# A change to a kernel

A Trainium2 kernel in raw Bass for eight cores. Each change is traced through the code before it is run; then its result is given, and at the end why.

## The inputs

From the reference program:

~~~python
kernel_name = 'mk_adaln_d2_jaxref_r8_90e687'
~~~

The reference program's inputs, by name, type and shape, before any split over the cores:

~~~text
L0_attn_X: float32 [16, 512, 128]
L0_attn_W_q: float32 [128, 256]
L0_attn_W_k: float32 [128, 256]
L0_attn_W_v: float32 [128, 256]
L0_attn_W_o: float32 [256, 128]
L0_attn_lambda_q1: float32 [8, 16]
L0_attn_lambda_k1: float32 [8, 16]
L0_attn_lambda_q2: float32 [8, 16]
L0_attn_lambda_k2: float32 [8, 16]
L0_attn_rms_scale: float32 [32]
L0_ffn_m1: float32 [128, 64]
L0_ffn_m2: float32 [64, 8, 64]
L0_ffn_mb: float32 [8, 64]
L0_ffn_w1: float32 [128, 8, 64]
L0_ffn_w2: float32 [64, 8, 128]
L0_ffn_b2: float32 [128]
L0_c: float32 [16, 128]
L0_wmod: float32 [128, 768]
L1_attn_W_qkv: float32 [128, 3072]
L1_attn_W_out: float32 [1024, 128]
L1_ffn_wqkv: float32 [2, 128, 1536]
L1_ffn_q_scale: float32 [2, 64]
L1_ffn_k_scale: float32 [2, 64]
L1_ffn_wo: float32 [2, 512, 128]
L1_ffn_ln_g: float32 [2, 128]
L1_ffn_ln_b: float32 [2, 128]
L1_ffn_w1: float32 [2, 128, 682]
L1_ffn_b1: float32 [2, 682]
L1_ffn_w2: float32 [2, 341, 128]
L1_ffn_b2: float32 [2, 128]
L1_c: float32 [16, 128]
L1_wmod: float32 [128, 768]
~~~

## The kernel

This version passes the check below. Parts that the changes do not touch are left out, as marked.

~~~python
from contextlib import ExitStack
import numpy as np
import concourse.bass as bass
from concourse import mybir
from concourse.alu_op_type import AluOpType as ALU
ACT = mybir.ActivationFunctionType
AX = mybir.AxisListType
F32 = mybir.dt.float32
BF16 = mybir.dt.bfloat16
I32 = mybir.dt.int32
CORES = 8
P = 128
B_ALL, N, D = 16, 512, 128
B = B_ALL // CORES
NT = N // P
EPS = 1e-5
NEG = -1e30
H0, DH0 = 8, 16
LAMBDA_INIT = 0.8
FB, FX, FL = 8, 64, 64
H1, DH1 = 16, 64
DEPTH, HW, DHW, WIN = 2, 8, 64, 64
INNER = HW * DHW
HID = int(D * 4 * 2 / 3)
QK_SCALE = 8.0
NEWTON = 3
RSQRT = 1 + 3 * NEWTON
GUESS = float(0x5F3759DF)
CH = [min(P, HID - c * P) for c in range(-(-HID // P))]
NC = len(CH)
HEADS = 8
EXTRA = 65
PROB_SLOTS, TURN_SLOTS, BLANK_SLOTS = 4, 4, 4
TURN_LAG_QK = {False: 3, True: 6}
NORM_LAG = 5
TURN_LAG, MIX_LAG, END_LAG = 2, 4, 5
PAIR_LAG = 2
BEHIND = 65.0
ATT_BASE, ATT_COL = 0.3, 1.5 / 512
def host_tables():
# ... lines 41 to 47 left out
    half = np.arange(0, DHW, 2, dtype=f)
# ... lines 49 to 53 left out
    halves = lambda c, s_: (np.concatenate([c, c], 1).astype(f), np.concatenate([s_, -s_], 1).astype(f))
# ... lines 55 to 65 left out
    halves2 = np.tile(np.concatenate([tri, tri2, low, high], 1), (2, 1))
# ... lines 67 to 75 left out
class Signal:
    def __init__(self, ctx, nc, name, *per):
        self.sem, self.per = ctx.enter_context(nc.semaphore(name)), per
    def at(self, n, r=0):
        assert 1 <= n <= self.per[r], (n, r, self.per)
        return sum(self.per[:r]) + n
class Shape:
    def __init__(self, parts, local, out):
        self.parts, self.local, self.out = parts, local, out
        self.chains = HEADS * parts
        self.cells = []
        self.order = [1, 2, 3, 0] if local else list(range(NT))
        for qt in self.order:
            n = self.keys(qt)[1]
            m = min(4, N // n)
            self.cells += [(qt, c, m) for c in range(0, self.chains, m)]
        self.pairs = [(qt, p) for qt in self.order for p in range(self.chains // 2)]
        self.group = 4 * parts
        self.groups = NT * HEADS // 4
    def keys(self, qt):
        if self.local:
            return (0, P) if qt == 0 else (P * qt - WIN, P + WIN)
        return 0, P * (qt + 1)
    def tile(self, c):
        return c // 8 if self.parts == 2 else c // 2
    def blocks(self, i):
        qt, c0, m = self.cells[i]
        if self.local and qt:
            return [(c0 + u, 2 * P * u + P * e, qt - 1 + e) for u in range(m) for e in range(2)]
        n = self.keys(qt)[1]
        return [(c0 + u, n * u + P * kt, kt) for u in range(m) for kt in range(qt + 1)]
    def probs_at(self, i, u):
        qt = self.cells[i][0]
        n = self.keys(qt)[1]
        at = 2 * P * u + WIN if self.local and qt else n * u
        return slice(at, at + n)
    def pair(self, i, u):
        qt, c0, _ = self.cells[i]
        return self.pairs.index((qt, (c0 + u) // 2))
    def last_cell(self, pair):
        return max(i for i, (_, _, m) in enumerate(self.cells) for u in range(m) if self.pair(i, u) == pair)
    def group_of(self, i):
        qt, c0, _ = self.cells[i]
        return self.order.index(qt) * 2 + c0 // self.group
    def first(self, i):
        return self.cells[i][1] % self.group == 0
    def last(self, i):
        return (self.cells[i][1] + self.cells[i][2]) % self.group == 0
class Pairs:
    def __init__(self, pairs):
        self.pairs = pairs
        self.kinds = [[(3, 0)], [(2, 0), (0, 3 * P)], [(1, 0)]]
        self.cells = [(p, kind) for p in range(pairs) for kind in range(3)]
    def items(self, i):
        return [(qt, at, P * (qt + 1)) for qt, at in self.kinds[self.cells[i][1]]]
    def blocks(self, i):
        return [(qt, at + P * kt, kt) for qt, at, _ in self.items(i) for kt in range(qt + 1)]
    def last(self, i):
        return self.cells[i][1] == 2
FULL0 = Shape(2, False, 2 * DH0)
PAIR1 = Pairs(HEADS // 2)
LOCAL = Shape(1, True, DHW)
ROUNDS = [FULL0, PAIR1, PAIR1, LOCAL, LOCAL]
def attention_steps(A, weight=1.0):
    steps = [("att", ATT_BASE + ATT_COL * A.cells[i][2] * A.keys(A.cells[i][0])[1]) for i in range(len(A.cells))] + [("att", 0.8)] * END_LAG
    return [(name, weight * w) for name, w in steps]
def pair_steps(A):
    return [("att", 2.6)] * len(A.cells) + [("att", 0.8)] * PAIR_LAG
def proj_steps(local):
    return max(12, 8 + TURN_LAG_QK[local])
def stream_steps():
    steps = [("mod", 2)] * 4 + [("norm", 7), ("turn", 2.72), ("proj", 9.504), ("proj", 7.92)] + attention_steps(FULL0)
# ... lines 148 to 158 left out
STEPS = stream_steps()
def plan():
    ends = []
    for s in range(B):
        at = BEHIND * s
        for name, w in STEPS:
            ends.append((at + w / 2, s, name))
            at += w
    return [(s, name) for _, s, name in sorted(ends, key=lambda e: e[0])]
PLAN = plan()
def weave(streams):
    for s, name in PLAN:
        got = next(streams[s])
        assert got == name, (got, name)
def adaln_kernel(nc, a, out):
    with ExitStack() as ctx:
        def sb(name, shape, dt=F32):
            return ctx.enter_context(nc.sbuf_tensor(name, shape, dt))
        def signal(name, *per):
            return Signal(ctx, nc, name, *(per or (1,)))
        ps = ctx.enter_context(nc.psum_tensor("ps", [P, 8, N], F32))
        ident, identb, shift = sb("ident", [P, P]), sb("identb", [P, P], BF16), sb("shift", [P, 2 * P])
# ... lines 181 to 204 left out
        turns = sb("turns", [P, DEPTH, 4, NT, DHW])
        wqkv, wow = sb("wqkv", [P, DEPTH, 3 * INNER]), sb("wow", [P, DEPTH, 4, D])
        gw1, gw2 = sb("gw1", [P, DEPTH, 2 * HID]), sb("gw2", [P, DEPTH, NC, D])
        class Stream:
            def __init__(self, s):
# ... lines 210 to 219 left out
                self.turn = sb(n("turn"), [P, TURN_SLOTS, N])
                self.probs = sb(n("probs"), [P, PROB_SLOTS, N])
                self.o = sb(n("o"), [P, NT, N])
                self.rr = sb(n("rr"), [P, 2, 8])
                self.sums = sb(n("sums"), [P, HEADS // 2, NT, 2])
                self.st, self.mv = sb(n("st"), [P, NT, 2, 6]), sb(n("mv"), [P, NT, 2])
# ... lines 226 to 229 left out
                self.rot = [(self.o if u < NT else self.probs)[:, u % NT, :] for u in range(2 * NT)]
                self.sq = self.blank[:, :, :, :].rearrange("p (s c) e n -> p s (c e n)", s=2)
                self.spread = self.blank[:, 0:2, :, :].rearrange("p s e n -> p (s e n)")
                self.parts = self.hT[:, :].rearrange("p (u d) -> p u d", u=2)
                self.oT = self.q
                self.lrT = self.k[0:FL + 1, 0, :]
                self.eq, self.mask, self.hid0 = (self.probs[:, i, :] for i in range(3))
                self.aT = self.q
                self.gel, self.hid = self.q[:, 0:NC, :], self.k[:, 0:NC, :]
                pairs = [0 if A is PAIR1 else len(A.pairs) for A in ROUNDS]
                cells = [len(A.cells) for A in ROUNDS]
                banks = [len(A.cells) * (2 if A is PAIR1 else 1) for A in ROUNDS]
                self.x_loaded = signal(n("x_loaded"), 16)
                self.stored = signal(n("stored"), 16)
                self.stat = signal(n("stat"), 4, 4, 4, 4, 8, 8)
                self.aggr = signal(n("aggr"), *[4] * 6)
                self.var_eps = signal(n("var_eps"), *[1] * 6)
                self.rstd_done = signal(n("rstd_done"), *[1] * 6)
                self.xhat = signal(n("xhat"), 4, 4, 4, 4, 8, 8)
                self.turned = signal(n("turned"), 1, 1, 1, 0, 1, 1)
                self.h_ready = signal(n("h_ready"), 1, 1, 1, 0, 1, 1)
                self.proj = signal(n("proj"), 6, 12, 12, 12, 12)
                self.v_ready = signal(n("v_ready"), 2, 4, 4, 4, 4)
                self.q0_ready = signal(n("q0_ready"), 2)
                self.k0_ready = signal(n("k0_ready"), 2)
                self.prod = signal(n("prod"), 0, 16, 16, 16, 16)
                self.rotated = signal(n("rotated"), 0, 16, 16, 16, 16)
                self.turned_qk = signal(n("turned_qk"), 0, 8, 8, 8, 8)
                self.qk_ready = signal(n("qk_ready"), 0, 8, 8, 8, 8)
                self.v_ones = signal(n("v_ones"), 1, 1)
                self.squared = signal(n("squared"), 8, 8)
                self.ss = signal(n("ss"), 8, 8)
                self.ss_kept = signal(n("ss_kept"), *[1] * 4)
                self.rn_step = signal(n("rn_step"), *[RSQRT] * 4)
                self.normed = signal(n("normed"), 8, 8)
                self.blanked = signal(n("blanked"), *pairs)
                self.scores = signal(n("scores"), *banks)
                self.maxed = signal(n("maxed"), *banks)
                self.exped = signal(n("exped"), *banks)
                self.turned_p = signal(n("turned_p"), *banks)
                self.copied = signal(n("copied"), *cells)
                self.mixed = signal(n("mixed"), *cells)
                self.inverse = signal(n("inverse"), *[A.pairs if A is PAIR1 else A.groups * A.parts for A in ROUNDS])
                self.spread_done = signal(n("spread_done"), *[A.pairs if A is PAIR1 else 0 for A in ROUNDS])
                self.copied1 = signal(n("copied1"), *[len(A.cells) if A is PAIR1 else 0 for A in ROUNDS])
                self.o_ready = signal(n("o_ready"), *[A.pairs if A is PAIR1 else A.groups for A in ROUNDS])
                self.o_joined = signal(n("o_joined"), FULL0.groups)
                self.edged = signal(n("edged"), 1, 1)
                self.o_squared = signal(n("o_squared"))
                self.o_ss = signal(n("o_ss"))
                self.o_ms = signal(n("o_ms"))
                self.rms_step = signal(n("rms_step"), RSQRT)
                self.o_scaled = signal(n("o_scaled"))
                self.o_turned = signal(n("o_turned"), 2, 0, 0, 4, 4)
                self.oT_act = signal(n("oT_act"), 1, 0, 0, 2, 2)
                self.oT_dve = signal(n("oT_dve"), 1, 0, 0, 2, 2)
                self.out = signal(n("out"), *[1] * 5)
# ... lines 287 to 310 left out
            def bank(self, n):
                return ps[:, self.base + n, :]
            def tiles(self, n):
                return self.bank(n).rearrange("p (t d) -> p t d", t=NT)
# ... lines 315 to 331 left out
        loaded = {part: ctx.enter_context(nc.semaphore("loaded_" + part)) for part in loads}
        s_const, s_silu, s_modc, s_mod, s_gate, s_lam, s_masks, s_wo0, s_turns = (ctx.enter_context(nc.semaphore("s_" + w)) for w in (
            "const", "silu", "modc", "mod", "gate", "lam", "masks", "wo0", "turns"))
        CONSTS = 6 + 2 * B
        GATED = 3 + 4
        block = ctx.enter_context(nc.Block())
        def wait_loaded(eng, part):
            eng.wait_ge(loaded[part], 16 * len(loads[part]))
        def issue(eng, part):
            for dst, src in loads[part]:
                eng.dma_start(dst, src).then_inc(loaded[part], 16)
        @block.sync
        def _(sp):
# ... lines 345 to 356 left out
        def pe_norm_turn(pe, st, n, xhats, bank):
            pe.wait_ge(st.xhat.sem, st.xhat.at(xhats, n))
            for t in range(NT):
                ins = pe.transpose(st.bank(bank)[:, t * P:(t + 1) * P], st.tmp[:, t, :], ident[:, :])
            ins.then_inc(st.turned.sem, 1)
        def pe_scores(pe, st, A, r, i):
# ... lines 363 to 365 left out
            if i >= 2:
                pe.wait_ge(st.exped.sem, st.exped.at(i - 1, r))
            pe.wait_ge(st.blanked.sem, st.blanked.at(A.pair(i, m - 1) + 1, r))
            mask = band[:, P + WIN - n:] if A.local else causal
            w = mask.shape[1]
            for u in range(m):
                pe.matmul(bank[:, u * n:(u + 1) * n], st.blank[:, A.pair(i, u) % BLANK_SLOTS, (c0 + u) % 2, :], st.k[:, A.tile(c0 + u), k0:k0 + n], start=True, stop=False)
                ins = pe.matmul(bank[:, (u + 1) * n - w:(u + 1) * n], identb[:, :], mask, start=False, stop=True)
            ins.then_inc(st.scores.sem, 1)
        def pe_turn(pe, st, A, r, i):
            pe.wait_ge(st.exped.sem, st.exped.at(i + 1, r))
            if i >= 1:
                pe.wait_ge(st.copied.sem, st.copied.at(i, r))
            for b, (_, at, _) in enumerate(A.blocks(i)):
                ins = pe.transpose(st.bank(2)[:, b * P:(b + 1) * P], st.probs[:, i % PROB_SLOTS, at:at + P], ident[:, :])
            ins.then_inc(st.turned_p.sem, 1)
        def pe_mix(pe, st, A, r, i, v):
            w = A.out + 1
            if i == 0:
                pe.wait_ge(st.v_ones.sem, st.v_ones.at(1, min(r, 1)))
            pe.wait_ge(st.copied.sem, st.copied.at(i + 1, r))
            if A.first(i) and i:
                pe.wait_ge(st.o_ready.sem, st.o_ready.at(A.group_of(i), r))
            blocks = A.blocks(i)
            for b, (c, _, kt) in enumerate(blocks):
# ... lines 391 to 394 left out
        def pe_attention(pe, st, A, r, v):
            for i in range(len(A.cells) + END_LAG):
                if i < len(A.cells):
                    pe_scores(pe, st, A, r, i)
                if 0 <= i - MIX_LAG < len(A.cells):
                    pe_mix(pe, st, A, r, i - MIX_LAG, v)
                if 0 <= i - TURN_LAG < len(A.cells):
                    pe_turn(pe, st, A, r, i - TURN_LAG)
                yield "att"
        def pe_pair_scores(pe, st, A, r, k):
            pair, first = A.cells[k][0], 2 * k
            if k >= 2:
                pe.wait_ge(st.copied1.sem, st.copied1.at(k - 1, r))
            if k >= 1:
                pe.wait_ge(st.copied.sem, st.copied.at(k, r))
            for qt, at, n in A.items(k):
                for e in range(2):
                    half = slice(64 * e, 64 * e + 64)
                    pe.matmul(st.bank((first + e) % 3)[:, at:at + n], st.q[half, pair, qt * P:(qt + 1) * P], st.k[half, pair, 0:n], start=True, stop=False)
                for h in range(2):
                    for e in range(2):
                        half, to = slice(64 * e, 64 * e + 64), at + n - P + WIN * h
                        ins = pe.matmul(st.bank((first + e) % 3)[:, to:to + WIN], picks[h][half, :], steps[h][half, :], start=False, stop=(h == 1))
                        if h and qt == A.items(k)[-1][0]:
                            ins.then_inc(st.scores.sem, 1)
        def pe_pair_turn(pe, st, A, r, k):
            for e in range(2):
                pe.wait_ge(st.exped.sem, st.exped.at(2 * k + e + 1, r))
                for _, at, _ in A.blocks(k):
                    to = at + 2 * P * e if A.last(k) else at
                    ins = pe.transpose(st.bank((2 * k + (0 if A.last(k) else e)) % 3)[:, to:to + P], st.probs[:, 2 * (k % 2) + e, at:at + P], ident[:, :])
                if e or not A.last(k):
                    ins.then_inc(st.turned_p.sem, 1)
        def pe_pair_spread(pe, st, A, r, k):
            pe.wait_ge(st.spread_done.sem, st.spread_done.at(A.cells[k][0] + 1, r))
            for qt in range(NT):
                ins = pe.transpose(st.bank((2 * k + 1) % 3)[:, qt * P:(qt + 1) * P], st.spread[:, qt * P:(qt + 1) * P], ident[:, :])
            ins.then_inc(st.turned_p.sem, 1)
        def pe_pair_mix(pe, st, A, r, k):
            pair = A.cells[k][0]
            pe.wait_ge(st.copied.sem, st.copied.at(k + 1, r))
            if not A.last(k):
                pe.wait_ge(st.copied1.sem, st.copied1.at(k + 1, r))
            if pair and k % 3 == 0:
                pe.wait_ge(st.o_ready.sem, st.o_ready.at(pair, r))
            for qt, at, kt in A.blocks(k):
                for e in range(2):
                    part = st.turn[:, 2 * (k % 2), at + 2 * P * e:at + 2 * P * e + P] if A.last(k) else st.turn[:, 2 * (k % 2) + e, at:at + P]
                    ins = pe.matmul(st.bank(3)[64 * e:64 * e + 64, qt * P:(qt + 1) * P], st.v1[:, kt, 2 * pair + e, 0:DH1], part, start=(kt == 0), stop=(kt == qt))
            ins.then_inc(st.mixed.sem, 1)
        def pe_pair_attention(pe, st, A, r):
            pe.wait_ge(st.qk_ready.sem, st.qk_ready.at(8, r))
            pe.wait_ge(st.v_ready.sem, st.v_ready.at(4, r))
            for k in range(len(A.cells) + PAIR_LAG):
                if k >= 2 and A.last(k - 2):
                    pe_pair_spread(pe, st, A, r, k - 2)
                if 0 <= k - 1 < len(A.cells):
                    pe_pair_turn(pe, st, A, r, k - 1)
                if k >= PAIR_LAG:
                    pe_pair_mix(pe, st, A, r, k - PAIR_LAG)
                if k < len(A.cells):
                    pe_pair_scores(pe, st, A, r, k)
                yield "att"
        def pe_pair_out(pe, st, A, r, wo):
            pe.wait_ge(st.o_ready.sem, st.o_ready.at(A.pairs, r))
            for qt in range(NT):
                for f in range(A.pairs):
                    ins = pe.matmul(st.bank(0)[:, qt * P:(qt + 1) * P], st.oT[:, f, qt * P:(qt + 1) * P], wo[:, f, :], start=(f == 0), stop=(f == A.pairs - 1))
            ins.then_inc(st.out.sem, 1)
            yield "out"
        def pe_flip_out(pe, st, A, r, wo):
# ... lines 466 to 470 left out
            yield "flip"
            pe.wait_ge(st.oT_act.sem, st.oT_act.at(blocks // 2, r))
            pe.wait_ge(st.oT_dve.sem, st.oT_dve.at(blocks // 2, r))
            for qt in range(NT):
                for f in range(blocks):
# ... lines 476 to 499 left out
        def pe_mod_rows(pe):
            for b in range(B):
                for n, (l, seg) in enumerate(((0, 2), (0, 5), (1, 2), (1, 5), (1, 3), (1, 4))):
                    to = ps[:, 5 + b, n * D:(n + 1) * D] if n < 4 else ps[:, 7, (2 * b + n - 4) * D:(2 * b + n - 3) * D]
                    ins = pe.matmul(to, cT[:, l, b:b + 1].to_broadcast([P, P]), wmod[l][:, seg * D:(seg + 1) * D], start=True, stop=True)
            ins.then_inc(s_mod, 1)
        def pe_stream(pe, st):
# ... lines 507 to 584 left out
            for l in range(DEPTH):
# ... lines 586 to 600 left out
                yield from pe_attention(pe, st, LOCAL, r, st.v1)
                pe.wait_ge(st.o_ready.sem, st.o_ready.at(LOCAL.groups, r))
                yield from pe_flip_out(pe, st, LOCAL, r, wow[:, l])
                pe.wait_ge(st.y_att.sem, st.y_att.at(1, l))
# ... lines 605 to 629 left out
        def _(pe):
            wait_loaded(pe, "first")
            pe.wait_ge(s_silu, 4)
            for l in range(2):
                for n, seg in enumerate((0, 1, 3, 4)):
                    ins = pe.matmul(ps[:, 4, (4 * l + n) * B:(4 * l + n + 1) * B], wmod[l][:, seg * D:(seg + 1) * D], cT[:, l, :], start=True, stop=True)
            ins.then_inc(s_modc, 1)
            pe.wait_ge(s_const, CONSTS)
            weave([pe_stream(pe, st) for st in streams])
        def act_norm_end(act, st, n, bank, scale, bias):
            act.wait_ge(st.turned.sem, st.turned.at(1, n))
            act.activation(st.hT[:, :], st.bank(bank), ACT.Identity, bias=bias, scale=scale).then_inc(st.h_ready.sem, 1)
        def act_attention(act, st, A, r):
            for i in range(len(A.cells) + END_LAG):
                t = i - TURN_LAG
                if 0 <= t < len(A.cells):
                    act.wait_ge(st.turned_p.sem, st.turned_p.at(t + 1, r))
                    if t >= TURN_SLOTS:
                        act.wait_ge(st.mixed.sem, st.mixed.at(t - TURN_SLOTS + 1, r))
                    n = P * len(A.blocks(t))
                    act.copy(st.turn[:, t % TURN_SLOTS, 0:n], st.bank(2)[:, 0:n]).then_inc(st.copied.sem, 1)
                if i < len(A.cells):
                    qt, c0, m = A.cells[i]
                    n = A.keys(qt)[1]
                    act.wait_ge(st.maxed.sem, st.maxed.at(i + 1, r))
                    if i >= PROB_SLOTS:
                        act.wait_ge(st.turned_p.sem, st.turned_p.at(i - PROB_SLOTS + 1, r))
                    if A.local and i == 0:
                        act.wait_ge(st.edged.sem, st.edged.at(1, r - 3))
                    for u in range(m):
                        col = A.chains * qt + c0 + u
                        ins = act.activation(st.probs[:, i % PROB_SLOTS, A.probs_at(i, u)], st.bank(i % 2)[:, u * n:(u + 1) * n], ACT.Exp, bias=st.nm[:, col:col + 1])
                    ins.then_inc(st.exped.sem, 1)
                yield "att"
        def act_pair_attention(act, st, A, r):
            for k in range(len(A.cells) + PAIR_LAG):
                t = k - 1
                if 0 <= t < len(A.cells):
                    pair = A.cells[t][0]
                    if t >= 2:
                        act.wait_ge(st.turned_p.sem, st.turned_p.at(2 * t - (3 if A.last(t - 2) else 2), r))
                    for e in range(2):
                        act.wait_ge(st.maxed.sem, st.maxed.at(2 * t + e + 1, r))
                        for qt, at, n in A.items(t):
                            col = 2 * (NT * pair + qt) + e
                            ins = act.activation(st.probs[:, 2 * (t % 2) + e, at:at + n], st.bank((2 * t + e) % 3)[:, at:at + n], ACT.Exp,
                                                 bias=st.nm[:, col:col + 1], accum_out=st.sums[:, pair, qt, e:e + 1])
                        ins.then_inc(st.exped.sem, 1)
                    act.wait_ge(st.turned_p.sem, st.turned_p.at(2 * t + 1, r))
                    if t >= 2:
                        act.wait_ge(st.mixed.sem, st.mixed.at(t - 1, r))
                    act.copy(st.turn[:, 2 * (t % 2), :], st.bank(2 * t % 3)).then_inc(st.copied.sem, 1)
                yield "att"
        def act_flip(act, st, A, r):
            for f in range(0, HEADS * A.out // P, 2):
                act.wait_ge(st.o_turned.sem, st.o_turned.at(f + 1, r))
                act.copy(st.oT[:, f, :], st.bank(f)).then_inc(st.oT_act.sem, 1)
            yield "flip"
            yield "out"
        def act_project(act, st, r, local):
            for n in range(proj_steps(local)):
                if local and n < 8:
                    act.wait_ge(st.proj.sem, st.proj.at(n + 1, r))
                    if n >= 2:
                        act.wait_ge(st.ss.sem, st.ss.at(n - 1, r - 3))
                    act.activation(st.sq[:, n % 2, :], st.bank(n % 3), ACT.Square).then_inc(st.squared.sem, 1)
                if 8 <= n < 12:
                    act.wait_ge(st.proj.sem, st.proj.at(n + 1, r))
                    act.copy(st.v1[:, n - 8, :, 0:DH1], st.bank(n % 3).rearrange("p (h d) -> p h d", d=DH1)).then_inc(st.v_ready.sem, 1)
                u = n - TURN_LAG_QK[local]
                if 0 <= u < 8:
                    act.wait_ge(st.turned_qk.sem, st.turned_qk.at(u + 1, r))
                    act.copy((st.k if u < NT else st.q)[:, :, u % NT * P:(u % NT + 1) * P], st.bank(3).rearrange("p (f n) -> p f n", n=P)).then_inc(st.qk_ready.sem, 1)
                yield "proj"
        def act_stream(act, st):
# ... lines 705 to 721 left out
            act.wait_ge(st.o_joined.sem, st.o_joined.at(FULL0.groups))
            act.activation(st.probs[:, 0:2, :].rearrange("p s (t n) -> p (s t) n", n=256), st.o[:, :, 0:256], ACT.Square).then_inc(st.o_squared.sem, 1)
            yield "rms"
            yield "scale"
# ... lines 726 to 729 left out
            act.wait_ge(st.f_low.sem, st.f_low.at(1))
            act.copy(st.lrT[0:FL, :], st.bank(0)[0:FL, :]).then_inc(st.f_lowc.sem, 1)
            act.copy(st.lrT[FL:FL + 1, :], one[FL:FL + 1, :].to_broadcast([1, N])).then_inc(st.f_lowc.sem, 1)
            yield "low"
            for t in range(NT):
# ... lines 735 to 737 left out
                act.wait_ge(st.f_turned.sem, st.f_turned.at(t + 1))
                act.copy(st.aT[:, :, t * P:(t + 1) * P], st.bank(2).rearrange("p (j n) -> p j n", j=4)).then_inc(st.f_aT.sem, 1)
                yield "lift"
            yield "ffn"
# ... lines 742 to 751 left out
            for l in range(DEPTH):
                r = 3 + l
                act.wait_ge(st.y_turned.sem, st.y_turned.at(1, l))
                act.copy(st.hT[0:64, :], st.bank(2)[0:64, :]).then_inc(st.y_shift.sem, 1)
                act.copy(st.hT[64:128, 1:N], st.bank(2)[64:128, 0:N - 1]).then_inc(st.y_shift.sem, 1)
                act.copy(st.hT[64:128, 0:1], zero[64:128, :]).then_inc(st.y_shift.sem, 1)
                yield "shift"
                yield from act_project(act, st, r, True)
# ... lines 760 to 772 left out
        def _(act):
            wait_loaded(act, "first")
            act.activation(cE[:, :, :], cT[:, :, :], ACT.Exp, scale=-1.0).then_inc(s_silu, 1)
            act.wait_ge(s_lam, 3)
            act.activation(lamd[:, :, :], lamd[:, :, :], ACT.Exp).then_inc(s_lam, 1)
            act.wait_ge(s_const, CONSTS)
            weave([act_stream(act, st) for st in streams])
        def pool_rstd(pool, st, n):
            pool.wait_ge(st.aggr.sem, st.aggr.at(4, n))
            pool.tensor_tensor(st.var[:, :], st.mv[:, :, 1], epsc[:, :].to_broadcast([P, NT]), ALU.add).then_inc(st.var_eps.sem, 1)
            pool.wait_ge(st.var_eps.sem, st.var_eps.at(1, n))
            pool.tensor_tensor(st.rstd[:, :], st.var[:, :], mhalf[:, :].to_broadcast([P, NT]), ALU.pow).then_inc(st.rstd_done.sem, 1)
        def pool_attention(pool, st, A, r):
            def blank(p):
                qt, pair = A.pairs[p]
                if p >= BLANK_SLOTS:
                    pool.wait_ge(st.scores.sem, st.scores.at(A.last_cell(p - BLANK_SLOTS) + 1, r))
                if r:
                    pool.wait_ge(st.qk_ready.sem, st.qk_ready.at(NT + qt + 1, r))
                keep = parts8[:, 2 * (pair % 4):2 * (pair % 4) + 2] if A.parts == 2 else heads2
                pool.tensor_tensor(st.blank[:, p % BLANK_SLOTS, :, :], st.q[:, A.tile(2 * pair), qt * P:(qt + 1) * P].unsqueeze(1).to_broadcast([P, 2, P]),
                                   keep.unsqueeze(2).to_broadcast([P, 2, P]), ALU.mult).then_inc(st.blanked.sem, 1)
            done = 0
            for i in range(len(A.cells) + END_LAG):
# ... lines 797 to 799 left out
                if A.local and i == 0:
                    pool.wait_ge(st.turned_qk.sem, st.turned_qk.at(8, r))
                    pool.memset(st.probs[:, :, :].rearrange("p s (u n) -> p s u n", u=2)[:, :, :, 0:WIN], 0.0).then_inc(st.edged.sem, 1)
                g = i - END_LAG
                if A.parts == 2 and g >= 0 and A.last(g):
                    qt, g = A.cells[g][0], A.group_of(g)
                    pool.wait_ge(st.o_ready.sem, st.o_ready.at(g + 1, r))
                    both = st.parts[:, g % 2, :].rearrange("p (h s d) -> p h s d", s=2, d=A.out)
                    to = st.o[:, qt, g % 2 * P:(g % 2 + 1) * P].rearrange("p (h d) -> p h d", d=A.out)
                    pool.tensor_tensor(to, both[:, :, 0], both[:, :, 1], ALU.add).then_inc(st.o_joined.sem, 1)
                yield "att"
        def pool_pair_attention(pool, st, A, r):
            for k in range(len(A.cells) + PAIR_LAG):
                if 0 <= k - 1 < len(A.cells) and A.last(k - 1):
                    pair = A.cells[k - 1][0]
                    if pair:
                        pool.wait_ge(st.turned_p.sem, st.turned_p.at(2 * (k - 3), r))
                    pool.wait_ge(st.inverse.sem, st.inverse.at(pair + 1, r))
                    pool.tensor_copy(st.spread.rearrange("p (w d) -> p w d", d=DH1), st.sums[:, pair, :, :].rearrange("p t e -> p (t e)").unsqueeze(2).to_broadcast([P, 2 * NT, DH1])).then_inc(st.spread_done.sem, 1)
                yield "att"
        def pool_project(pool, st, r, local):
            for n in range(proj_steps(local)):
                if n < 8:
                    pool.wait_ge(st.prod.sem, st.prod.at(2 * n + 2, r))
                    pairs = lambda w, e: w.rearrange("p (h two i) -> p h two i", two=2, i=DHW // 2)[:, :, e, :] if local else w.rearrange("p (n two) -> p n two", two=2)[:, :, e]
                    for e in range(2):
                        pool.tensor_tensor(pairs(st.rot[n], e), pairs(st.prods[n % 2][:, 0, :], e), pairs(st.prods[n % 2][:, 1, :], 1 - e), ALU.add).then_inc(st.rotated.sem, 1)
                yield "proj"
        def pool_stream(pool, st):
# ... lines 829 to 892 left out
        def dve_stats(dve, st, n, src, moved=None):
            for t in range(NT):
                if moved is None:
                    dve.bn_stats(st.st[:, t, 0, :], src[:, t, :]).then_inc(st.stat.sem, 1)
                else:
                    dve.bn_stats(st.st[:, t, 0, :], src[:, t, 0:64]).then_inc(st.stat.sem, 1)
                    dve.bn_stats(st.st[:, t, 1, :], moved[:, t, :]).then_inc(st.stat.sem, 1)
            dve.wait_ge(st.stat.sem, st.stat.at(4 if moved is None else 8, n))
            dve.tensor_copy(idle[:, 0:1], mhalf[:, 0:1])
            for t in range(NT):
                dve.bn_aggr(st.mv[:, t, :], st.st[:, t, 0, :] if moved is None else st.st[:, t, :, :]).then_inc(st.aggr.sem, 1)
        def dve_xhat(dve, st, n, src, moved=None):
            dve.wait_ge(st.rstd_done.sem, st.rstd_done.at(1, n))
            halves = ((slice(0, D), src),) if moved is None else ((slice(0, 64), src[:, :, 0:64]), (slice(64, D), moved))
            for t in range(NT):
                for part, w in halves:
                    dve.tensor_scalar(st.tmp[:, t, part], w[:, t, :], st.mv[:, t, 0:1], st.rstd[:, t:t + 1], ALU.subtract, ALU.mult).then_inc(st.xhat.sem, 1)
        def dve_rsqrt(dve, step, r, x, y, t):
            dve.tensor_scalar(y.bitcast(I32), x.bitcast(I32), -0.5, GUESS, ALU.mult, ALU.add).then_inc(step.sem, 1)
            for n in range(NEWTON):
                dve.wait_ge(step.sem, step.at(3 * n + 1, r))
                dve.scalar_tensor_tensor(t, x, -0.5, y, ALU.mult, ALU.mult).then_inc(step.sem, 1)
                dve.wait_ge(step.sem, step.at(3 * n + 2, r))
                dve.tensor_tensor(t, t, y, ALU.mult).then_inc(step.sem, 1)
                dve.wait_ge(step.sem, step.at(3 * n + 3, r))
                dve.scalar_tensor_tensor(y, t, 1.5, y, ALU.add, ALU.mult).then_inc(step.sem, 1)
        def dve_attention(dve, st, A, r):
            for i in range(len(A.cells) + END_LAG):
                e = i - END_LAG
                if e >= 0 and A.last(e):
                    dve_over_sums(dve, st, A, r, e)
                if i < len(A.cells):
                    qt, c0, m = A.cells[i]
                    n = A.keys(qt)[1]
                    col = A.chains * qt + c0
                    dve.wait_ge(st.scores.sem, st.scores.at(i + 1, r))
                    dve.tensor_reduce(st.nm[:, col:col + m], st.bank(i % 2)[:, 0:m * n].rearrange("p (m n) -> p m n", n=n), AX.X, ALU.max, negate=True).then_inc(st.maxed.sem, 1)
                yield "att"
        def dve_over_sums(dve, st, A, r, i):
# ... lines 932 to 936 left out
            dve.wait_ge(st.mixed.sem, st.mixed.at(i + 1, r))
            dve.reciprocal(inv, sums[:, :, A.out]).then_inc(st.inverse.sem, 1)
            dve.wait_ge(st.inverse.sem, st.inverse.at(A.parts * g + 1, r))
            if A.parts == 2:
                second = inv.rearrange("p (h s) -> p h s", s=2)[:, :, 1]
                dve.tensor_tensor(second, second, neglam[:, g % 2 * 4:g % 2 * 4 + 4], ALU.mult).then_inc(st.inverse.sem, 1)
                dve.wait_ge(st.inverse.sem, st.inverse.at(2 * g + 2, r))
                to = st.parts[:, g % 2, :].rearrange("p (c d) -> p c d", d=A.out)
                if g >= 2:
                    dve.wait_ge(st.o_joined.sem, st.o_joined.at(g - 1))
            dve.tensor_tensor(to, sums[:, :, 0:A.out], inv.unsqueeze(2).to_broadcast([P, A.group, A.out]), ALU.mult).then_inc(st.o_ready.sem, 1)
        def dve_pair_attention(dve, st, A, r):
            for k in range(len(A.cells) + PAIR_LAG):
                if k >= 2 and A.last(k - 2):
                    dve.wait_ge(st.turned_p.sem, st.turned_p.at(2 * k - 2, r))
                    dve.tensor_copy(st.turn[:, 2 * (k % 2) + 1, :], st.bank((2 * k - 3) % 3)).then_inc(st.copied1.sem, 1)
                t = k - 1
                if 0 <= t < len(A.cells) and A.last(t):
                    sums = st.sums[:, A.cells[t][0], :, :]
                    dve.wait_ge(st.exped.sem, st.exped.at(2 * t + 2, r))
                    dve.reciprocal(sums, sums).then_inc(st.inverse.sem, 1)
                elif 0 <= t < len(A.cells):
                    dve.wait_ge(st.turned_p.sem, st.turned_p.at(2 * t + 2, r))
                    if t >= 2:
                        dve.wait_ge(st.mixed.sem, st.mixed.at(t - 1, r))
                    dve.tensor_copy(st.turn[:, 2 * (t % 2) + 1, :], st.bank((2 * t + 1) % 3)).then_inc(st.copied1.sem, 1)
                if k >= 2 and A.last(k - 2):
                    pair = A.cells[k - 2][0]
                    dve.wait_ge(st.mixed.sem, st.mixed.at(k - 1, r))
                    dve.wait_ge(st.copied1.sem, st.copied1.at(k - 1, r))
                    dve.tensor_tensor(st.oT[:, pair, :], st.bank(3), st.turn[:, 2 * (k % 2) + 1, :], ALU.mult).then_inc(st.o_ready.sem, 1)
                if k < len(A.cells):
                    pair = A.cells[k][0]
                    for e in range(2):
                        dve.wait_ge(st.scores.sem, st.scores.at(2 * k + e + 1, r))
                        for qt, at, n in A.items(k):
                            col = 2 * (NT * pair + qt) + e
                            ins = dve.tensor_reduce(st.nm[:, col:col + 1], st.bank((2 * k + e) % 3)[:, at:at + n], AX.X, ALU.max, negate=True)
                        ins.then_inc(st.maxed.sem, 1)
                yield "att"
        def dve_flip(dve, st, A, r):
            for f in range(1, HEADS * A.out // P, 2):
                dve.wait_ge(st.o_turned.sem, st.o_turned.at(f + 1, r))
                dve.tensor_copy(st.oT[:, f, :], st.bank(f)).then_inc(st.oT_dve.sem, 1)
            yield "flip"
        def dve_gated(dve, st, n, bank, row):
            dve.tensor_tensor(st.tmp[:, :, :], st.tiles(bank), modb[:, st.s, row:row + 1, :].to_broadcast([P, NT, D]), ALU.mult).then_inc(st.gated.sem, 1)
            dve.wait_ge(st.gated.sem, st.gated.at(1, n))
            dve.tensor_tensor(st.x[:, :, :], st.x[:, :, :], st.tmp[:, :, :], ALU.add).then_inc(st.x_ready.sem, 1)
        def dve_project(dve, st, r, local):
            by_heads = lambda w: w.rearrange("p (h d) -> p h d", d=DHW)
            for n in range(proj_steps(local)):
# ... lines 989 to 991 left out
                if n < 8:
# ... lines 993 to 999 left out
                    for e in range(2):
                        table = turns[:, r - 3, 2 * w + e, t, :] if local else rope[:, e, t, :]
                        dve.scalar_tensor_tensor(by_heads(st.prods[n % 2][:, e, :]), by_heads(st.bank(n % 3)), DH1 ** -0.5 if w and not local else 1.0,
                                                 table.unsqueeze(1).to_broadcast([P, HEADS, DHW]), ALU.mult, ALU.mult).then_inc(st.prod.sem, 1)
                u = n - NORM_LAG
                if local and 0 <= u < 8:
                    half, part = 2 * (r - 3) + u // NT, slice(32 * (u // NT), 32 * (u // NT + 1))
                    if u % NT == 0:
                        dve.wait_ge(st.ss.sem, st.ss.at(u + NT, r - 3))
                        dve.tensor_scalar(st.ssn[:, part], st.ssn[:, part], 1e-24, None, ALU.max).then_inc(st.ss_kept.sem, 1)
                        dve.wait_ge(st.ss_kept.sem, st.ss_kept.at(1, half))
                        dve_rsqrt(dve, st.rn_step, half, st.ssn[:, part], st.rn[:, part], st.nw[:, part])
                        dve.wait_ge(st.rn_step.sem, st.rn_step.at(RSQRT, half))
                    dve.wait_ge(st.rotated.sem, st.rotated.at(2 * u + 2, r))
                    dve.tensor_tensor(by_heads(st.rot[u]), by_heads(st.rot[u]), st.rn[:, 8 * u:8 * u + 8].unsqueeze(2).to_broadcast([P, HEADS, DHW]),
                                      ALU.mult).then_inc(st.normed.sem, 1)
                yield "proj"
        def dve_mod_columns(dve):
            dve.wait_ge(s_modc, 1)
            dve.tensor_copy(modc[:, :, :], ps[:, 4, 0:8 * B].rearrange("p (s b) -> p s b", b=B)).then_inc(s_modc, 1)
            dve.wait_ge(s_modc, 2)
            dve.tensor_scalar(modc[:, 1:8:2, :], modc[:, 1:8:2, :], 1.0, None, ALU.add).then_inc(s_modc, 1)
            dve.wait_ge(s_lam, 4)
            dve.scalar_tensor_tensor(neglam[:, :], lamd[:, 1, :], -LAMBDA_INIT, lamd[:, 0, :], ALU.add, ALU.subtract).then_inc(s_lam, 1)
        def dve_mod_rows(dve):
            dve.wait_ge(s_mod, 1)
            gates = ps[:, 5:5 + B, :].rearrange("p b (n d) -> p b n d", d=D)
            dve.tensor_scalar(sign, gates, 0.0, 2.0, ALU.is_ge, ALU.mult).then_inc(s_gate, 1)
            yield "mod"
            dve.wait_ge(s_gate, 1)
            dve.tensor_scalar(sign, sign, -1.0, None, ALU.add).then_inc(s_gate, 1)
            yield "mod"
            dve.wait_ge(s_gate, 2)
            dve.tensor_tensor(size, gates, sign, ALU.mult).then_inc(s_gate, 1)
            yield "mod"
            dve.wait_ge(s_gate, 3)
            for b in range(B):
                dve.scalar_tensor_tensor(modb[:, b, 0:4, :], size[:, b], 0.25, sign[:, b], ALU.max, ALU.mult).then_inc(s_gate, 1)
            rows1 = ps[:, 7, :].rearrange("p (b n d) -> p b n d", b=B, n=2)
            dve.tensor_copy(modb[:, :, 4, :], rows1[:, :, 0, :]).then_inc(s_gate, 1)
            dve.tensor_scalar(modb[:, :, 5, :], rows1[:, :, 1, :], 1.0, None, ALU.add).then_inc(s_gate, 1)
            wait_loaded(dve, "layer0")
            dve.tensor_scalar(qks[:, :, 1, :], qks[:, :, 1, :], QK_SCALE, None, ALU.mult).then_inc(s_wo0, 1)
            dve.tensor_scalar(wo0[:, :, :], wo0[:, :, :], rmsc, 1.0 - LAMBDA_INIT, ALU.mult, ALU.mult).then_inc(s_wo0, 1)
            yield "mod"
        def dve_stream(dve, st):
# ... lines 1046 to 1065 left out
            dve.wait_ge(st.o_squared.sem, st.o_squared.at(1))
            dve.tensor_reduce(st.ssn[:, 0:32], st.probs[:, 0:2, :].rearrange("p s (g d) -> p (s g) d", d=2 * DH0), AX.X, ALU.add).then_inc(st.o_ss.sem, 1)
            dve.wait_ge(st.o_ss.sem, st.o_ss.at(1))
            dve.tensor_scalar(st.ssn[:, 0:32], st.ssn[:, 0:32], 1.0 / (2 * DH0), EPS, ALU.mult, ALU.add).then_inc(st.o_ms.sem, 1)
            yield "rms"
            dve.wait_ge(st.o_ms.sem, st.o_ms.at(1))
# ... lines 1072 to 1074 left out
            dve.tensor_tensor(heads(st.o[:, :, 0:256]), heads(st.o[:, :, 0:256]),
                              st.rn[:, 0:32].rearrange("p (t h) -> p t h", h=H0).unsqueeze(3).to_broadcast([P, NT, H0, 2 * DH0]), ALU.mult).then_inc(st.o_scaled.sem, 1)
            yield "scale"
            yield from dve_flip(dve, st, FULL0, 0)
# ... lines 1079 to 1090 left out
            for t in range(NT):
                dve.wait_ge(st.f_logit.sem, st.f_logit.at(t + 1))
                dve.tensor_reduce(st.mx[:, 0, :], blocks(st.bank(1)), AX.X, ALU.max).then_inc(st.f_pick.sem, 1)
                dve.wait_ge(st.f_pick.sem, st.f_pick.at(5 * t + 1))
                dve.tensor_tensor(blocks(st.eq), blocks(st.bank(1)), largest(0), ALU.is_equal).then_inc(st.f_pick.sem, 1)
# ... lines 1096 to 1195 left out
def lay_out(g):
# ... lines 1197 to 1199 left out
    twice = lambda v: np.tile(v, P // len(v))[:, None]
# ... lines 1201 to 1232 left out
def kernel(**inputs):
# ... lines 1234 to 1241 left out
    for core in range(CORES):
# ... lines 1243 to 1245 left out
    aps = {n: nc.dram_tensor(f"in_{n}_dram", v.shape, _mybir.dt.from_np(v.dtype), kind="ExternalInput").ap() for n, v in maps[0].items()}
    out = nc.dram_tensor("out_0_dram", (B, N, D), F32, kind="ExternalOutput").ap()
# ... lines 1248 to 1251 left out
~~~

## The check

Each version is built for the chip and then run in the instruction-level simulator with its race detector on. The run must end, and the outputs must be finite and agree with the reference within bounds. A version can fail by a data race, a semaphore race, a deadlock, NaN or inf, wrong values, a read of memory that it has not written, or a refusal by the build. The simulator fills memory that was never written with NaN and refuses most reads of bytes that still belong to an earlier tile. The race detector takes semaphore waits and drains, with what follows from them, as order. Queue order serves between TensorE's matmuls and transposes, except in the row-tile case below; on another engine it does not order a compute instruction's write after an earlier compute instruction's read, whatever the distance. It also counts as data races, when nothing orders them, two engines on one PSUM bank and 32-partition quadrant, reads included; two matmuls from different row tiles of one tiling mode into one bank and quadrant; and two Pool instructions in which different Q7 cores both read or both write the same 16 partitions, the cores being counted from each operand's start partition. A wait on an engine's compute instruction covers its earlier compute instructions. Most reads of SBUF or PSUM bytes last written under another tensor's name are refused, padding included.

## Change 1, to the kernel above

~~~diff
--- before.py
+++ after.py
@@ -132,6 +132,16 @@
         return [(qt, at + P * kt, kt) for qt, at, _ in self.items(i) for kt in range(qt + 1)]
     def last(self, i):
         return self.cells[i][1] == 2
+    def ends(self, i):
+        return sum(self.last(c) for c in range(i))
+    def turns(self, i, n):
+        return 2 * i + self.ends(i) + n
+    def spread_turn(self, i):
+        return self.turns(i, 2) + 1
+    def copies(self, i):
+        return i + 1 + self.ends(i)
+    def spread_copy(self, i):
+        return self.copies(i) + 1
 FULL0 = Shape(2, False, 2 * DH0)
 PAIR1 = Pairs(HEADS // 2)
 LOCAL = Shape(1, True, DHW)
@@ -239,6 +249,7 @@
                 pairs = [0 if A is PAIR1 else len(A.pairs) for A in ROUNDS]
                 cells = [len(A.cells) for A in ROUNDS]
                 banks = [len(A.cells) * (2 if A is PAIR1 else 1) for A in ROUNDS]
+                ends = [A.pairs if A is PAIR1 else 0 for A in ROUNDS]
                 self.x_loaded = signal(n("x_loaded"), 16)
                 self.stored = signal(n("stored"), 16)
                 self.stat = signal(n("stat"), 4, 4, 4, 4, 8, 8)
@@ -266,12 +277,12 @@
                 self.scores = signal(n("scores"), *banks)
                 self.maxed = signal(n("maxed"), *banks)
                 self.exped = signal(n("exped"), *banks)
-                self.turned_p = signal(n("turned_p"), *banks)
+                self.turned_p = signal(n("turned_p"), *[b + e for b, e in zip(banks, ends)])
                 self.copied = signal(n("copied"), *cells)
                 self.mixed = signal(n("mixed"), *cells)
                 self.inverse = signal(n("inverse"), *[A.pairs if A is PAIR1 else A.groups * A.parts for A in ROUNDS])
                 self.spread_done = signal(n("spread_done"), *[A.pairs if A is PAIR1 else 0 for A in ROUNDS])
-                self.copied1 = signal(n("copied1"), *[len(A.cells) if A is PAIR1 else 0 for A in ROUNDS])
+                self.copied1 = signal(n("copied1"), *[len(A.cells) + A.pairs if A is PAIR1 else 0 for A in ROUNDS])
                 self.o_ready = signal(n("o_ready"), *[A.pairs if A is PAIR1 else A.groups for A in ROUNDS])
                 self.o_joined = signal(n("o_joined"), FULL0.groups)
                 self.edged = signal(n("edged"), 1, 1)
@@ -404,7 +415,7 @@
         def pe_pair_scores(pe, st, A, r, k):
             pair, first = A.cells[k][0], 2 * k
             if k >= 2:
-                pe.wait_ge(st.copied1.sem, st.copied1.at(k - 1, r))
+                pe.wait_ge(st.copied1.sem, st.copied1.at(A.spread_copy(k - 2) if A.last(k - 2) else A.copies(k - 2), r))
             if k >= 1:
                 pe.wait_ge(st.copied.sem, st.copied.at(k, r))
             for qt, at, n in A.items(k):
@@ -418,28 +429,33 @@
                         if h and qt == A.items(k)[-1][0]:
                             ins.then_inc(st.scores.sem, 1)
         def pe_pair_turn(pe, st, A, r, k):
+            blocks = A.blocks(k)
+            pe.wait_ge(st.exped.sem, st.exped.at(2 * k + 2, r))
             for e in range(2):
-                pe.wait_ge(st.exped.sem, st.exped.at(2 * k + e + 1, r))
-                for _, at, _ in A.blocks(k):
-                    to = at + 2 * P * e if A.last(k) else at
-                    ins = pe.transpose(st.bank((2 * k + (0 if A.last(k) else e)) % 3)[:, to:to + P], st.probs[:, 2 * (k % 2) + e, at:at + P], ident[:, :])
-                if e or not A.last(k):
-                    ins.then_inc(st.turned_p.sem, 1)
+                for b, (_, at, _) in enumerate(blocks):
+                    to = 64 * (len(blocks) * e + b)
+                    for h in range(2):
+                        half = slice(64 * h, 64 * h + 64)
+                        ins = pe.transpose(st.bank((2 * k + h) % 3)[:, to:to + 64], st.probs[half, 2 * (k % 2) + e, at:at + P], ident[half, half])
+                        if e and b == len(blocks) - 1:
+                            ins.then_inc(st.turned_p.sem, 1)
         def pe_pair_spread(pe, st, A, r, k):
             pe.wait_ge(st.spread_done.sem, st.spread_done.at(A.cells[k][0] + 1, r))
+            pe.wait_ge(st.copied1.sem, st.copied1.at(A.copies(k), r))
             for qt in range(NT):
                 ins = pe.transpose(st.bank((2 * k + 1) % 3)[:, qt * P:(qt + 1) * P], st.spread[:, qt * P:(qt + 1) * P], ident[:, :])
             ins.then_inc(st.turned_p.sem, 1)
         def pe_pair_mix(pe, st, A, r, k):
             pair = A.cells[k][0]
             pe.wait_ge(st.copied.sem, st.copied.at(k + 1, r))
-            if not A.last(k):
-                pe.wait_ge(st.copied1.sem, st.copied1.at(k + 1, r))
+            pe.wait_ge(st.copied1.sem, st.copied1.at(A.copies(k), r))
             if pair and k % 3 == 0:
                 pe.wait_ge(st.o_ready.sem, st.o_ready.at(pair, r))
-            for qt, at, kt in A.blocks(k):
+            blocks = A.blocks(k)
+            for b, (qt, at, kt) in enumerate(blocks):
                 for e in range(2):
-                    part = st.turn[:, 2 * (k % 2), at + 2 * P * e:at + 2 * P * e + P] if A.last(k) else st.turn[:, 2 * (k % 2) + e, at:at + P]
+                    to = 64 * (len(blocks) * e + b)
+                    part = st.turn[:, 2 * (k % 2):2 * (k % 2) + 2, to:to + 64]
                     ins = pe.matmul(st.bank(3)[64 * e:64 * e + 64, qt * P:(qt + 1) * P], st.v1[:, kt, 2 * pair + e, 0:DH1], part, start=(kt == 0), stop=(kt == qt))
             ins.then_inc(st.mixed.sem, 1)
         def pe_pair_attention(pe, st, A, r):
@@ -667,7 +683,7 @@
                 if 0 <= t < len(A.cells):
                     pair = A.cells[t][0]
                     if t >= 2:
-                        act.wait_ge(st.turned_p.sem, st.turned_p.at(2 * t - (3 if A.last(t - 2) else 2), r))
+                        act.wait_ge(st.turned_p.sem, st.turned_p.at(A.turns(t - 2, 2), r))
                     for e in range(2):
                         act.wait_ge(st.maxed.sem, st.maxed.at(2 * t + e + 1, r))
                         for qt, at, n in A.items(t):
@@ -675,10 +691,13 @@
                             ins = act.activation(st.probs[:, 2 * (t % 2) + e, at:at + n], st.bank((2 * t + e) % 3)[:, at:at + n], ACT.Exp,
                                                  bias=st.nm[:, col:col + 1], accum_out=st.sums[:, pair, qt, e:e + 1])
                         ins.then_inc(st.exped.sem, 1)
-                    act.wait_ge(st.turned_p.sem, st.turned_p.at(2 * t + 1, r))
+                    act.wait_ge(st.turned_p.sem, st.turned_p.at(A.turns(t, 1), r))
                     if t >= 2:
                         act.wait_ge(st.mixed.sem, st.mixed.at(t - 1, r))
-                    act.copy(st.turn[:, 2 * (t % 2), :], st.bank(2 * t % 3)).then_inc(st.copied.sem, 1)
+                        if A.last(t - 2):
+                            act.wait_ge(st.o_ready.sem, st.o_ready.at(A.cells[t - 2][0] + 1, r))
+                    n = P * len(A.blocks(t))
+                    act.copy(st.turn[:, 2 * (t % 2), 0:n], st.bank(2 * t % 3)[:, 0:n]).then_inc(st.copied.sem, 1)
                 yield "att"
         def act_flip(act, st, A, r):
             for f in range(0, HEADS * A.out // P, 2):
@@ -813,7 +832,7 @@
                 if 0 <= k - 1 < len(A.cells) and A.last(k - 1):
                     pair = A.cells[k - 1][0]
                     if pair:
-                        pool.wait_ge(st.turned_p.sem, st.turned_p.at(2 * (k - 3), r))
+                        pool.wait_ge(st.turned_p.sem, st.turned_p.at(A.spread_turn(k - 4), r))
                     pool.wait_ge(st.inverse.sem, st.inverse.at(pair + 1, r))
                     pool.tensor_copy(st.spread.rearrange("p (w d) -> p w d", d=DH1), st.sums[:, pair, :, :].rearrange("p t e -> p (t e)").unsqueeze(2).to_broadcast([P, 2 * NT, DH1])).then_inc(st.spread_done.sem, 1)
                 yield "att"
@@ -946,25 +965,28 @@
                     dve.wait_ge(st.o_joined.sem, st.o_joined.at(g - 1))
             dve.tensor_tensor(to, sums[:, :, 0:A.out], inv.unsqueeze(2).to_broadcast([P, A.group, A.out]), ALU.mult).then_inc(st.o_ready.sem, 1)
         def dve_pair_attention(dve, st, A, r):
+            halves = lambda w: w.rearrange("p (u n) -> p u n", u=2)
             for k in range(len(A.cells) + PAIR_LAG):
+                inverses = st.turn[:, 2 * (k % 2):2 * (k % 2) + 2, 256:512]
                 if k >= 2 and A.last(k - 2):
-                    dve.wait_ge(st.turned_p.sem, st.turned_p.at(2 * k - 2, r))
-                    dve.tensor_copy(st.turn[:, 2 * (k % 2) + 1, :], st.bank((2 * k - 3) % 3)).then_inc(st.copied1.sem, 1)
+                    dve.wait_ge(st.turned_p.sem, st.turned_p.at(A.spread_turn(k - 2), r))
+                    dve.tensor_copy(inverses, halves(st.bank((2 * k - 3) % 3))).then_inc(st.copied1.sem, 1)
                 t = k - 1
-                if 0 <= t < len(A.cells) and A.last(t):
-                    sums = st.sums[:, A.cells[t][0], :, :]
-                    dve.wait_ge(st.exped.sem, st.exped.at(2 * t + 2, r))
-                    dve.reciprocal(sums, sums).then_inc(st.inverse.sem, 1)
-                elif 0 <= t < len(A.cells):
-                    dve.wait_ge(st.turned_p.sem, st.turned_p.at(2 * t + 2, r))
+                if 0 <= t < len(A.cells):
+                    if A.last(t):
+                        sums = st.sums[:, A.cells[t][0], :, :]
+                        dve.wait_ge(st.exped.sem, st.exped.at(2 * t + 2, r))
+                        dve.reciprocal(sums, sums).then_inc(st.inverse.sem, 1)
+                    dve.wait_ge(st.turned_p.sem, st.turned_p.at(A.turns(t, 2), r))
                     if t >= 2:
                         dve.wait_ge(st.mixed.sem, st.mixed.at(t - 1, r))
-                    dve.tensor_copy(st.turn[:, 2 * (t % 2) + 1, :], st.bank((2 * t + 1) % 3)).then_inc(st.copied1.sem, 1)
+                    n = P * len(A.blocks(t))
+                    dve.tensor_copy(st.turn[:, 2 * (t % 2) + 1, 0:n], st.bank((2 * t + 1) % 3)[:, 0:n]).then_inc(st.copied1.sem, 1)
                 if k >= 2 and A.last(k - 2):
                     pair = A.cells[k - 2][0]
                     dve.wait_ge(st.mixed.sem, st.mixed.at(k - 1, r))
-                    dve.wait_ge(st.copied1.sem, st.copied1.at(k - 1, r))
-                    dve.tensor_tensor(st.oT[:, pair, :], st.bank(3), st.turn[:, 2 * (k % 2) + 1, :], ALU.mult).then_inc(st.o_ready.sem, 1)
+                    dve.wait_ge(st.copied1.sem, st.copied1.at(A.spread_copy(k - 2), r))
+                    dve.tensor_tensor(halves(st.oT[:, pair, :]), halves(st.bank(3)), inverses, ALU.mult).then_inc(st.o_ready.sem, 1)
                 if k < len(A.cells):
                     pair = A.cells[k][0]
                     for e in range(2):
~~~

### Trace

1. Hunks in order.
 - `Pairs` gains counters `ends`, `turns`, `spread_turn`, `copies`, `spread_copy`.
 - `Stream` declares `turned_p` with 24+4 per pair round and `copied1` with 12+4.
 - `pe_pair_scores` changes its `copied1` wait.
 - `pe_pair_turn` now transposes 64-partition halves of `probs` into banks 2k%3 and (2k+1)%3.
 - `pe_pair_spread` gains a `copied1` wait.
 - `pe_pair_mix` reads both `turn` slots as [128, 2, 64].
 - ACT changes its `turned_p` counts, adds an `o_ready` wait and copies `0:n`.
 - Pool changes its `turned_p` count.
 - DVE puts the inverses into columns 256:512 of two `turn` slots, copies the second bank for last cells too, and multiplies in halves.

2. Do the `turned_p` counts match PE's order? `pe_pair_attention` at step k issues spread(k-2), turn(k-1), mix(k-2), scores(k). Each turn increments twice, at e=1 and the last b, for h=0 and then h=1. The sequence is turn0 (1,2), turn1 (3,4), turn2 (5,6), spread2 (7), turn3 (8,9). `turns(3,1)` = 6+1+1 = 8, and `spread_turn(2)` = 4+0+2+1 = 7. For the last cell, `turns(11,2)` = 22+3+2 = 27 and the spread is 28, which equals the declared 24+4. Other rounds add 0. The counts hold.

3. Do the `copied1` counts match? DVE at step k does the spread copy of k-2 first, then the copy of k-1. The sequence is c0=1, c1=2, c2=3, s2=4, c3=5. `copies(3)` = 3+1+1 = 5 and `spread_copy(2)` = 4. The end is `copies(11)` = 11+1+3 = 15, with the spread copy at 16, as declared.

4. Layout. The turn writes `to = 64*(len(blocks)*e+b)`: kind 0 has 4 blocks, so `to` is 0..448 and ends at 512. Kind 1 has 3+1 = 4 blocks. Kind 2 has 2 blocks and fills 0:256. The copy widths `P * len(A.blocks(t))` are 512, 512 and 256. The input `probs[half, at:at+P]` is [64, 128], so the output is [128 keys, 64 queries]; `ident[half, half]` is a 64×64 identity on the same partitions. Slot h holds queries 64h..64h+63. The mix's [128, 2, 64] therefore runs in query order over 128 elements, matching an output of [64, 128] in count. A three-dimensional moving pattern is within the operand form of the chip.

5. Could two row tiles meet in one bank? Turn h uses partitions 64h.. and bank (2k+h)%3. For k=0 row tile 0 goes to bank 0 and row tile 64 to bank 1, so each bank sees one row tile. Scores(0) used the same pairing, with e in place of h. Scores(1) writes bank 2 with e=0 and bank 0 with e=1. Bank 0 was last written by turn(0) h=0. The line `pe.wait_ge(st.copied.sem, st.copied.at(k, r))` with k=1 waits for ACT's copy, which waited for `turns(0,1)`. Ordered.

6. Middle trip, k=4, after last cell 2. Spread(2) goes to bank 5%3 = 2, which holds turn(2) h=1. The new wait `copies(2)` = 3 covers DVE's copy of it. Turn(3) uses banks 0 and 1, and scores(4) banks 2 and 0. Bank 2 needs the spread copy, and `A.spread_copy(k - 2)` = 4 is waited for. Bank 0 held turn(3) h=0, and `copied.at(4)` covers cell 3. Bank 1, with turn(3) h=1, is untouched until scores(5), banks 1 and 2, which waits `copies(3)` = 5.

7. Is turn(k) allowed to overwrite both score banks? Each bank now receives both e, so both exps must be done. `exped.at(2 * k + 2, r)` comes before any transpose, and exped follows maxed. ACT reads bank 2t after `turns(t,1)`, while PE may still be writing h=1, but that is bank 2t+1, and the mix is in bank 3. The Trainium skill's TensorE page says matmuls start and complete in program order, so the h=0 increment covers all of bank 2t.

8. Can probs be overwritten early? ACT's exp for t=2 waits `turns(0,2)` = 2; for t=4 it waits `turns(2,2)` = 6. Every half of both e slots has been read by then.

9. Do the inverses at 256:512 overwrite live data? At k=4 they go to slots 0 and 1, which cell 0 filled to 512 and cell 2 to 256. Mix(0) must have finished: at DVE step 3, t=2, the wait `mixed.at(1)` precedes. Mix(0) itself waited for ACT's copy, so the write after ACT's write in slot 0 is ordered too. Mix(2) reads only 0:256, disjoint.

10. Who overwrites the inverses? Cell 4 is kind 1 with 512 columns in slots 0 and 1. On ACT, `if A.last(t - 2)` waits `o_ready.at(1)`, the multiply that read them. On DVE itself the copy of cell 4 at step 5 has no `o_ready` wait, and queue order is not enough for a write after a read. It does wait `turns(4,2)`. Turn(4) waited exped(4), and exped waited `maxed` of cell 4, a DVE reduce issued in step 4 after the multiply. A wait on an instruction covers its earlier ones, so the chain closes.

11. Are the values right? The spread transposed is bank[64e+d, 128qt+q]. `halves` splits columns at 256 for the copy, for bank 3 and for `oT` alike, so elements line up. The multiply has one PSUM input and one SBUF input, with all start partitions 0. It waits `spread_copy(k-2)` and `mixed.at(k-1)`. Bank 3 is not rewritten before `o_ready.at(pair)` at k%3==0.

12. Deadlock? At k=4 PE's spread needs DVE's copy of cell 2 (DVE step 3, needing PE's turn(2) in step 3) and Pool's spread (DVE's reciprocal, issued before that copy's wait). Scores(4) needs ACT's copy of cell 3, which needs turn(3), just issued, and mix(1). It also needs the spread copy, DVE's first act of step 4, which depends on PE's spread of the same step, already issued. ACT's t=4 wait on `o_ready` 1 needs DVE step 4: mix(2) in PE step 4, after ACT's copy of 2. No wait points to a later step, so the weave of two streams, whose yields are unchanged, keeps its order.

13. Pool: at k=6 (last cell 5) it waits `spread_turn(2)` = 7, the reader of `spread`. At k=12 it waits `spread_turn(8)` = 16+2+2+1 = 21. Right.

14. End of round: k=13 multiplies from slots 2 and 3. `pe_pair_out` waits all four `o_ready`, so next-round work from the projection on follows. Lines left out of `dve_project` and the streams are not judged.

15. Weighing: every count, bank and slot traced closes. The riskiest access is DVE's own overwrite of the odd slot's inverses, closed by the `maxed` → `exped` → `turned_p` chain, with ACT's side closed by the new `o_ready` wait. What remains is only how the builder takes the [128, 2, 64] moving operand against a two-dimensional output. The forecast is a pass.

Verdict before the run: it passes the check (chance of passing: 88 in 100).

### Result

The version passed the check. It also gave the right result on a Trainium2 chip.

## Why change 1 passed

A near version failed with a data race:

~~~text
PsumBankConflict: PSUM bank conflict (core 0): PE WRITE(ps) and the earlier Activation READ(ps) both use PSUM bank 0, partitions 0-31, and nothing orders them: the earlier instruction is Activation instruction #271 and engine PE is only synchronized with Activation instructions through #270.
Prior Instruction I-5949 : ACT TensorCopy wait:S[s0_mixed]>=46 out=[dt.float32@s0_turn_set+1024:[[2048, 128], [1, 512]]] in=[dt.float32@ps_set:[[4096, 128], [1, 512]]]  update:S[s0_copied]++1
[cut]
~~~

From that version to this one:

~~~diff
--- before.py
+++ after.py
@@ -136,5 +136,5 @@
         return sum(self.last(c) for c in range(i))
     def turns(self, i, n):
-        return 2 * i + (self.ends(i - 1) if i else 0) + n
+        return 2 * i + self.ends(i) + n
     def spread_turn(self, i):
         return self.turns(i, 2) + 1
~~~

The place most easily broken is the count behind ACT's copy out of the turn bank, in the cell after a last one. In `pe_pair_attention`, step k=4 issues the spread of cell 2 (`turned_p` 7) and then the turn of cell 3 (8 and 9). `return 2 * i + self.ends(i) + n` gives `turns(3, 1)` = 6 + 1 + 1 = 8, the last h=0 transpose into bank 0.

The near version uses `self.ends(i - 1)`, which is `ends(2)` = 0, and gives 7. The spread alone meets that, so the copy can start while turn 3 is still unwritten.

The message fits cell 3. FULL0 has 4+8+16+16 = 44 cells, so `s0_mixed` >= 46 is the second mix of round 1 (`t - 1` = 2). The output at 1024 is slot 2 of `turn`, and 6 % 3 is bank 0. PE's turn had waited only for cell 3's exps, which ACT issues before the copy. That fits "only synchronized with Activation instructions through #270"; the PE write is likely a transpose of turn 3.

The deciding rule comes from the message: a PE write and an ACT read of one bank and quadrant need an order. The PSUM page says the same.

The trace in hindsight. Step 2 decided it: the sequence "spread2 (7), turn3 (8,9)" and `turns(3,1)` = 8 fix the offset that the near version gets wrong. Step 7 adds that the h=0 increment covers all of bank 2t. The recounts agree, among them `turns(11,2)` = 27, `copies(11)` = 15 and `spread_turn(8)` = 21. Step 14 leaves the later projection lines unjudged, since they are left out. The pass settles step 15's doubt on the [128, 2, 64] moving operand for the build and simulator, and the chip run settles it for the chip.

To carry over. When an extra increment joins a semaphore between regular ones, list the producer's issue order around it and check that the first wait after it counts it, since an offset one short is met by the extra increment instead of the intended one.
